# A change to a kernel

A Trainium2 kernel in Tile for eight cores. Each change is traced through the code before it is run; then its result is given, and at the end why.

## The inputs

From the reference program:

~~~python
kernel_name = 'mk_xattn_ffn_d2_seqx_r4_66ac8f'
~~~

The reference program's inputs, by name, type and shape, before any split over the cores:

~~~text
x: bfloat16 [2, 1024, 256]
ctx_1024: bfloat16 [2, 64, 256]
L0_xattn_W_q: bfloat16 [256, 256]
L0_xattn_W_k: bfloat16 [256, 256]
L0_xattn_W_v: bfloat16 [256, 256]
L0_xattn_W_fc: bfloat16 [256, 256]
L0_ffn_gate_w: bfloat16 [8, 256]
L0_ffn_experts_gate_up: bfloat16 [8, 704, 256]
L0_ffn_experts_down: bfloat16 [8, 256, 352]
L0_ffn_shared_gate_w: bfloat16 [704, 256]
L0_ffn_shared_up_w: bfloat16 [704, 256]
L0_ffn_shared_down_w: bfloat16 [256, 704]
L0_ffn_shared_expert_gate_w: bfloat16 [1, 256]
L1_xattn_Wq: bfloat16 [256, 256]
L1_xattn_bq: bfloat16 [256]
L1_xattn_Wk: bfloat16 [256, 256]
L1_xattn_bk: bfloat16 [256]
L1_xattn_Wv: bfloat16 [256, 256]
L1_xattn_bv: bfloat16 [256]
L1_xattn_Wo: bfloat16 [256, 256]
L1_xattn_bo: bfloat16 [256]
L1_ffn_Wr: bfloat16 [8, 256]
L1_ffn_A: bfloat16 [8, 64, 256]
L1_ffn_Bw: bfloat16 [8, 256, 64]
~~~

## The kernel

This version passes the check below.

~~~python
from concourse import mybir
import concourse.bass as bass
from concourse.masks import make_identity
AF = mybir.ActivationFunctionType
OP = mybir.AluOpType
BF = mybir.dt.bfloat16
F32 = mybir.dt.float32
AX = mybir.AxisListType
ET = mybir.EngineType
D = 256
E = 8
NI = 704
LNEXP = "natural_log_exp_and_others"
def input_shard_spec():
    return {
        "x": ("core_a", ("core_b", "hbm"), None),
        "ctx_1024": ("core_a", None, None),
    }
def kernel(tc, ins, outs):
    nc = tc.nc
    with (
        tc.sbuf_pool(name="w", bufs=1) as W,
        tc.sbuf_pool(name="t", bufs=2) as T,
        tc.psum_pool(name="big", bufs=5) as PB,
        tc.psum_pool(name="sm", bufs=2) as PS,
        tc.psum_pool(name="acc", bufs=1) as PA,
        tc.manual_schedule(engines={ET.PE, ET.Activation, ET.DVE, ET.Pool, ET.SP}),
    ):
        Kern(tc, ins, outs, W, T, PB, PS, PA).run()
class Kern:
    def __init__(self, tc, ins, outs, W, T, PB, PS, PA):
        self.tc, self.nc, self.ins, self.out = tc, tc.nc, ins, outs[0]
        self.W, self.T, self.PB, self.PS, self.PA = W, T, PB, PS, PA
    def sm(self, shape, dt=F32):
        return self.PS.tile(shape, dt, name="sm", tag="sm")
    def big(self, shape, dt=F32):
        return self.PB.tile(shape, dt, name="big", tag="b")
    def loads(self):
        nc, W, ins = self.nc, self.W, self.ins
        act, sp, pool, dve = nc.scalar, nc.sync, nc.gpsimd, nc.vector
        self.x0 = [W.tile([128, D], BF, name=f"x0_{t}") for t in range(2)]
        for t in range(2):
            act.dma_start(out=self.x0[t][:], in_=ins["x"][0, 128 * t:128 * t + 128, :])
        act.preload_act_table_set(LNEXP)
        self.ctxT = W.tile([128, 2, 64], BF, name="ctxT")
        sp.dma_start_transpose(out=self.ctxT[:], in_=ins["ctx_1024"][0])
        def wT(name, key):
            t = W.tile([128, 2, 256], BF, name=name)
            sp.dma_start_transpose(out=t[:], in_=ins[key][:, :])
            return t
        self.wk0 = wT("wk0", "L0_xattn_W_k")
        self.wq0 = wT("wq0", "L0_xattn_W_q")
        self.wv0 = wT("wv0", "L0_xattn_W_v")
        self.wo0 = wT("wo0", "L0_xattn_W_fc")
        self.warm = W.tile([128, 512], BF, name="warm")
        dve.memset(self.warm[:], 0.0)
        self.eps = W.tile([128, 1], F32, name="eps")
        dve.memset(self.eps[:], 1e-5)
        self.ident = W.tile([128, 128], BF, name="ident")
        make_identity(nc, self.ident[:])
        self.identf = W.tile([128, 128], F32, name="identf")
        make_identity(nc, self.identf[:])
        bsel = W.tile([128, 8, 2], F32, name="bsel")
        dve.memset(bsel[:], 0.0)
        dve.memset(bsel[0:1, 0:4, 0:1], 1.0)
        dve.memset(bsel[0:1, 4:8, 1:2], 1.0)
        self.e0 = W.tile([128, 2, 64], F32, name="e0")
        dve.tensor_copy(self.e0[:].unsqueeze(1), bsel[:, bass.ds(self.pid, 1), :].unsqueeze(3).broadcast_to([128, 1, 2, 64]))
        hm = W.tile([128, 8], BF, name="hmask")
        pool.memset(hm[:], 0.25)
        pool.affine_select(out=hm[:], in_=hm[:], compare_op=OP.is_ge, fill=0.0, base=0, pattern=[[-16, 8]], channel_multiplier=1)
        pool.affine_select(out=hm[:], in_=hm[:], compare_op=OP.is_ge, fill=0.0, base=15, pattern=[[16, 8]], channel_multiplier=-1)
        self.hm = hm
        self.mask2 = W.tile([128, 2], F32, name="mask2")
        dve.reduce_sum(self.mask2[:], hm[:].rearrange("p (j a) -> p a j", a=2), AX.X)
        self.sel4 = W.tile([128, 4], BF, name="sel4")
        dve.reduce_max(self.sel4[:], hm[:].rearrange("p (j a) -> p j a", a=2), AX.X)
        self.ones4 = W.tile([4, 1], BF, name="ones4")
        dve.memset(self.ones4[:], 1.0)
        self.vbd = []
        for l in range(2):
            vbd = W.tile([128, 8, 34], BF, name=f"vbd{l}")
            pool.memset(vbd[:], 0.0)
            pool.memset(vbd[0:64, :, 32:33], 1.0)
            pool.memset(vbd[64:128, :, 33:34], 1.0)
            self.vbd.append(vbd)
        gw = W.tile([9, 256], BF, name="gw")
        pool.dma_start(out=gw[0:8, :], in_=ins["L0_ffn_gate_w"][:, :])
        pool.dma_start(out=gw[8:9, :], in_=ins["L0_ffn_shared_expert_gate_w"][:, :])
        self.gw = gw
        self.sele = W.tile([128, 9 * 128], BF, name="sele")
        pool.memset(self.sele[:], 1.0)
        pool.affine_select(out=self.sele[:], in_=self.sele[:], compare_op=OP.is_ge, fill=0.0, base=0, pattern=[[1, 9 * 128]], channel_multiplier=-128)
        pool.affine_select(out=self.sele[:], in_=self.sele[:], compare_op=OP.is_ge, fill=0.0, base=127, pattern=[[-1, 9 * 128]], channel_multiplier=128)
        self.wTt = W.tile([128, 256], BF, name="wTt")
        dve.memset(self.wTt[:], 0.0)
        self.guT = W.tile([128, 2, E * NI], BF, name="guT")
        self.sgT = W.tile([128, 2, NI], BF, name="sgT")
        self.suT = W.tile([128, 2, NI], BF, name="suT")
        self.edT = [W.tile([128, 2, 512], BF, name=f"edT{i}") for i in range(4)]
        self.edL = [W.tile([128, 1, 1024], BF, name=f"edL{i}") for i in range(2)]
        self.sdT = W.tile([128, 5, 256], BF, name="sdT")
        self.sdL = W.tile([128, 1, 256], BF, name="sdL")
        gu_flat = ins["L0_ffn_experts_gate_up"].rearrange("e i f -> (e i) f")
        ed_flat = ins["L0_ffn_experts_down"].rearrange("e h i -> (e h) i")
        def gu(e, n):
            sp.dma_start_transpose(out=self.guT[:, :, e * NI:(e + n) * NI], in_=gu_flat[e * NI:(e + n) * NI, :])
        def ed(i):
            sp.dma_start_transpose(out=self.edT[i][:], in_=ed_flat[i * 512:(i + 1) * 512, 0:256])
        def edl(i):
            sp.dma_start_transpose(out=self.edL[i][:], in_=ed_flat[i * 1024:(i + 1) * 1024, 224:352])
        gu(0, 1), gu(1, 1), gu(2, 2), ed(0), edl(0), gu(4, 2), ed(1), gu(6, 2), ed(2)
        sp.dma_start_transpose(out=self.sgT[:], in_=ins["L0_ffn_shared_gate_w"][:, :])
        sp.dma_start_transpose(out=self.suT[:], in_=ins["L0_ffn_shared_up_w"][:, :])
        edl(1), ed(3)
        sp.dma_start_transpose(out=self.sdT[:], in_=ins["L0_ffn_shared_down_w"][:, 0:640])
        sp.dma_start_transpose(out=self.sdL[:], in_=ins["L0_ffn_shared_down_w"][:, 576:704])
    def loads1(self):
        nc, W, ins = self.nc, self.W, self.ins
        pool = nc.gpsimd
        def ld(name, shape, src):
            t = W.tile(shape, BF, name=name)
            pool.dma_start(out=t[:], in_=src)
            return t
        def wN(name, key):
            return ld(name, [128, 2, 256], ins[key][:, :].rearrange("(c p) o -> p c o", p=128))
        self.wk1 = wN("wk1", "L1_xattn_Wk")
        self.wv1 = wN("wv1", "L1_xattn_Wv")
        self.wq1 = wN("wq1", "L1_xattn_Wq")
        self.wo1 = wN("wo1", "L1_xattn_Wo")
        self.bq = ld("bq", [128, 2], ins["L1_xattn_bq"][:].rearrange("(c p) -> p c", p=128))
        self.bv = ld("bv", [128, 256], ins["L1_xattn_bv"][:].partition_broadcast(128))
        self.bo = ld("bo", [128, 256], ins["L1_xattn_bo"][:].partition_broadcast(128))
        self.wr = ld("wr", [8, 256], ins["L1_ffn_Wr"][:, :])
        self.An = ld("An", [128, 4, 256], ins["L1_ffn_A"].rearrange("(c e) r f -> (e r) c f", e=2))
        self.Bn = W.tile([128, 2, E, 64], BF, name="Bn")
        for c in range(2):
            pool.dma_start(out=self.Bn[:, c], in_=ins["L1_ffn_Bw"].rearrange("e (c p) r -> c p e r", p=128)[c])
        for i in range(2):
            pool.memset(self.edL[i][0:32], 0.0)
    def warmup(self, n):
        p = self.PA.tile([128, 512], F32, name="wrm", tag="acc")
        for _ in range(n):
            self.nc.tensor.matmul(p[:], self.warm[:, 0:128], self.warm[:], start=True, stop=True)
    def ctx_prep(self):
        dve, W = self.nc.vector, self.W
        ctxT = self.ctxT
        cm = W.tile([128, 2], F32, name="cm")
        dve.reduce_sum(cm[:], ctxT[:], AX.X)
        self.ctxc = W.tile([128, 2, 64], BF, name="ctxc")
        dve.scalar_tensor_tensor(self.ctxc[:], cm[:].unsqueeze(2).broadcast_to([128, 2, 64]), -1.0 / 64, ctxT[:], OP.mult, OP.add)
        self.ctxT2 = W.tile([128, 2, 2, 64], BF, name="ctxT2")
        dve.tensor_copy(self.ctxT2[:], ctxT[:].unsqueeze(2).broadcast_to([128, 2, 2, 64]))
    def ctx_k(self, l, wk):
        pe, dve = self.nc.tensor, self.nc.vector
        kp = self.sm([128, 2, 64])
        for c in range(2):
            for f in range(2):
                pe.matmul(kp[:, c], wk[:, f, 128 * c:128 * c + 128], self.ctxc[:, f, :], start=f == 0, stop=f == 1)
        kb = self.W.tile([128, 2, 2, 64], BF, name=f"kb{l}")
        dve.tensor_tensor(
            kb[:],
            kp[:].unsqueeze(2).broadcast_to([128, 2, 2, 64]),
            self.mask2[:].unsqueeze(1).unsqueeze(3).broadcast_to([128, 2, 2, 64]),
            OP.mult,
        )
        return kb
    def ctx_v(self, l, wv, bv):
        pe, dve, act = self.nc.tensor, self.nc.vector, self.nc.scalar
        vbd = self.vbd[l]
        vp = self.sm([128, 256])
        for f in range(2):
            pe.matmul(vp[:], self.ctxT2[:, f].rearrange("p a k -> p (a k)"), wv[:, f, :], start=f == 0, stop=f == 1)
        vv = vp[:].rearrange("p (t d) -> p t d", d=32)
        for a in range(2):
            r, cs = slice(64 * a, 64 * a + 64), slice(16 * a, 16 * a + 16)
            if bv is None:
                dve.tensor_copy(vbd[r, :, cs], vv[r, :, cs])
            else:
                bb = bv[:].rearrange("p (t d) -> p t d", d=32)
                dve.tensor_tensor(vbd[r, :, cs], vv[r, :, cs], bb[r, :, cs], OP.add)
        return vbd
    def ln_dve(self, S, x):
        dve, T = self.nc.vector, self.T
        S["x"] = x
        st = T.tile([128, 6], F32, name="st")
        S["mv"] = T.tile([128, 2], F32, name="mv")
        dve.bn_stats(st[:], x)
        dve.bn_aggr(S["mv"][:], st[:])
    def ln_act(self, S):
        act, T = self.nc.scalar, self.T
        ls = T.tile([128, 1], F32, name="ls")
        rs = S["rs"] = T.tile([128, 1], F32, name="rs", bufs=4)
        act.activation(ls[:], S["mv"][:, 1:2], AF.Ln, bias=self.eps[:])
        act.activation(rs[:], ls[:], AF.Exp, scale=-0.5)
    def ln_apply(self, S, name):
        xl = S["xl"] = self.T.tile([128, D], BF, name=name)
        self.nc.vector.tensor_scalar(xl[:], S["x"], S["mv"][:, 0:1], S["rs"][:], OP.subtract, OP.mult)
    def transpose2(self, x, name, eng):
        p = self.sm([128, 2, 128], BF)
        for c in range(2):
            self.nc.tensor.transpose(p[:, c], x[:, 128 * c:128 * c + 128], self.ident[:])
        o = self.T.tile([128, 2, 128], BF, name=name)
        eng(o[:], p[:])
        return o
    def at_q(self, S, wq, bq):
        pe = self.nc.tensor
        qp = self.sm([128, 2, 128])
        for c in range(2):
            for f in range(2):
                pe.matmul(qp[:, c], wq[:, f, 128 * c:128 * c + 128], S["xT"][:, f], start=f == 0, stop=f == 1)
        q = S["q"] = self.T.tile([128, 2, 128], BF, name="q")
        if bq is None:
            self.nc.vector.tensor_copy(q[:], qp[:])
        else:
            self.nc.vector.tensor_tensor(q[:], qp[:], bq[:].unsqueeze(2).broadcast_to([128, 2, 128]), OP.add)
    def at_s(self, S, kb):
        pe, act = self.nc.tensor, self.nc.scalar
        pT = S["pT"] = self.T.tile([128, 4, 2, 128], BF, name="pT")
        for j in range(4):
            r = slice(32 * j, 32 * j + 32)
            sT = self.big([128, 2, 128])
            for c in range(2):
                pe.matmul(sT[:, c], kb[r, c].rearrange("p a k -> p (a k)"), S["q"][r, c], start=True, stop=True)
            act.activation(pT[:, j], sT[:], AF.Exp)
    def bound_a(self, l, wq, bq):
        pe, dve, W = self.nc.tensor, self.nc.vector, self.W
        gp = self.sm([128, 2, 128])
        for c in range(2):
            for f in range(2):
                w = wq[:, f, 128 * c:128 * c + 128]
                pe.matmul(gp[:, c], w, w, start=f == 0, stop=f == 1)
        gm = self.gm = W.tile([128, 2, 128], BF, name=f"gm{l}")
        dve.tensor_tensor(
            gm[:].rearrange("p c (h d) -> p c h d", d=16),
            gp[:].rearrange("p c (h d) -> p c h d", d=16),
            self.hm[:].unsqueeze(1).unsqueeze(3).broadcast_to([128, 2, 8, 16]),
            OP.mult,
        )
        self.bsel = None
        if bq is not None:
            self.bsel = W.tile([128, 2, 4], BF, name=f"bsel{l}")
            dve.tensor_tensor(self.bsel[:], self.sel4[:].unsqueeze(1).broadcast_to([128, 2, 4]), bq[:].unsqueeze(2).broadcast_to([128, 2, 4]), OP.mult)
    def bound_b(self, l, kb):
        pe, dve, W = self.nc.tensor, self.nc.vector, self.W
        kf = kb[:].rearrange("p c a k -> p c (a k)")
        vp = self.sm([128, 2, 128])
        for c in range(2):
            pe.matmul(vp[:, c], self.gm[:, c], kf[:, c], start=True, stop=True)
        self.pr = W.tile([128, 2, 128], BF, name=f"pr{l}")
        dve.tensor_tensor(self.pr[:], vp[:], kf, OP.mult)
    def bound_c(self, l, kb):
        pe, dve, W = self.nc.tensor, self.nc.vector, self.W
        n = 1 if self.bsel is None else 2
        qd = self.sm([4, n, 256])
        pe.matmul(qd[:, 0], self.sel4[:], self.pr[:].rearrange("p c k -> p (c k)"), start=True, stop=True)
        mx = W.tile([4, 2], F32, name=f"mx{l}")
        if n == 2:
            for c in range(2):
                pe.matmul(qd[:, 1, 128 * c:128 * c + 128], self.bsel[:, c], kb[:, c].rearrange("p a k -> p (a k)"), start=True, stop=True)
        dve.reduce_max(mx[:, 0:1], qd[:, 0], AX.X)
        if n == 2:
            b2 = W.tile([4, 256], F32, name=f"b2{l}")
            self.nc.scalar.activation(b2[:], qd[:, 1], AF.Square)
            dve.reduce_max(mx[:, 1:2], b2[:], AX.X)
            dve.scalar_tensor_tensor(mx[:, 0:1], mx[:, 1:2], 32.0 / 8352.0, mx[:, 0:1], OP.mult, OP.add)
        over = self.over = W.tile([4, 1], BF, name=f"over{l}")
        dve.tensor_scalar(over[:], mx[:, 0:1], 6400.0 / 8352.0, None, OP.is_gt)
    def bound_d(self, l):
        pe, dve, W = self.nc.tensor, self.nc.vector, self.W
        cnt = self.sm([1, 1])
        pe.matmul(cnt[:], self.over[:], self.ones4[:], start=True, stop=True)
        fl = W.tile([1, 1], mybir.dt.int32, name=f"fl{l}")
        dve.tensor_copy(fl[:], cnt[:])
        self.fl = fl
    def load_flag(self):
        return self.nc.values_load(self.fl[0:1, 0:1], engines=[ET.PE, ET.Activation, ET.DVE], min_val=0, max_val=4)
    def at_safe(self, S, kb, vbd):
        pe, dve, act, T = self.nc.tensor, self.nc.vector, self.nc.scalar, self.T
        P = T.tile([128, 8, 128], BF, name="Psafe", bufs=1)
        for c in range(2):
            sp_ = self.big([128, 4, 128])
            for j in range(4):
                r = slice(32 * j, 32 * j + 32)
                pe.matmul(sp_[:, j], S["q"][r, c], kb[r, c].rearrange("p a k -> p (a k)"), start=True, stop=True)
            m = T.tile([128, 8], F32, name="msafe", bufs=1)
            dve.reduce_max(m[:], sp_[:].rearrange("p j (a k) -> p (j a) k", a=2), AX.X)
            d = T.tile([128, 8, 64], F32, name="dsafe", bufs=1)
            dve.tensor_tensor(d[:], sp_[:].rearrange("p j (a k) -> p (j a) k", a=2), m[:].unsqueeze(2).broadcast_to([128, 8, 64]), OP.subtract)
            act.activation(P[:, 4 * c:4 * c + 4].rearrange("p j k -> p (j k)"), d[:].rearrange("p h k -> p (h k)"), AF.Exp)
        for c in range(2):
            pp = self.big([128, 4, 128], BF)
            for j in range(4):
                pe.transpose(pp[:, j], P[:, 4 * c + j], self.ident[:])
            dve.tensor_copy(S["pT"][:, :, c], pp[:])
        o = S["o"]
        self.at_v(S, vbd, o)
    def at_v(self, S, vbd, o=None):
        pe, dve = self.nc.tensor, self.nc.vector
        np_ = self.sm([128, 8, 34])
        for j in range(4):
            for c in range(2):
                pe.matmul(np_[:, 4 * c + j], S["pT"][:, j, c], vbd[:, 4 * c + j], start=True, stop=True)
        rc = self.T.tile([128, 8, 2], F32, name="rc")
        dve.reciprocal(rc[:], np_[:, :, 32:34])
        if o is None:
            o = S["o"] = self.T.tile([128, D], BF, name="o")
        dve.tensor_tensor(
            o[:].rearrange("p (t a d) -> p t a d", a=2, d=16),
            np_[:, :, 0:32].rearrange("p t (a d) -> p t a d", d=16),
            rc[:].unsqueeze(3).broadcast_to([128, 8, 2, 16]),
            OP.mult,
        )
    def at_o(self, S, wo, res, name, dt=F32, x=None):
        pe, dve = self.nc.tensor, self.nc.vector
        fp = self.sm([128, D])
        for c in range(2):
            pe.matmul(fp[:], S["oT"][:, c], wo[:, c], start=c == 0, stop=c == 1)
        if x is None:
            x = self.W.tile([128, D], dt, name=name)
        dve.tensor_tensor(x[:], fp[:], res, OP.add)
        return x
    def router_prep(self):
        pe, dve, act, W = self.nc.tensor, self.nc.vector, self.nc.scalar, self.W
        gs = W.tile([9, 1], F32, name="gs")
        gcp = W.tile([9, 256], BF, name="gcp")
        act.activation(gcp[:], self.gw[:], AF.Copy, accum_out=gs[:])
        gc = W.tile([9, 256], F32, name="gc")
        dve.scalar_tensor_tensor(gc[:], gs[:].broadcast_to([9, 256]), -1.0 / D, self.gw[:], OP.mult, OP.add)
        self.gc = gc
    def router_prep2(self):
        pe, act, W, gc = self.nc.tensor, self.nc.scalar, self.W, self.gc
        gp = self.sm([128, 2, 16])
        for c in range(2):
            pe.transpose(gp[:, c, 0:9], gc[:, 128 * c:128 * c + 128], self.identf[0:9, 0:9])
        self.gT = W.tile([128, 2, 9], F32, name="gT")
        act.copy(self.gT[:], gp[:, :, 0:9])
    def router_t(self, S):
        p = self.sm([128, 2, 128])
        for c in range(2):
            self.nc.tensor.transpose(p[:, c], S["x1"][:, 128 * c:128 * c + 128], self.identf[:])
        S["x1Tp"] = p
    def router_tc(self, S):
        S["x1T"] = self.T.tile([128, 2, 128], F32, name="x1T")
        self.nc.scalar.copy(S["x1T"][:], S["x1Tp"][:])
    def router_mm(self, S, t):
        for f in range(2):
            self.nc.tensor.matmul(self.lp[:, t, 0:9], S["x1T"][:, f], self.gT[:, f], start=f == 0, stop=f == 1)
    def router_w(self, A, B):
        dve, act, T = self.nc.vector, self.nc.scalar, self.T
        lg = self.lg = T.tile([128, 2, 9], F32, name="lg")
        for t, S in ((0, A), (1, B)):
            dve.tensor_scalar(lg[:, t], self.lp[:, t, 0:9], S["rs"][:], None, OP.mult)
        m8 = T.tile([128, 2, 8], F32, name="m8")
        for t in range(2):
            dve.max(m8[:, t], lg[:, t, 0:8])
        d = T.tile([128, 2, 9], F32, name="dl")
        dve.tensor_copy(d[:, :, 8:9], lg[:, :, 8:9])
        dve.tensor_tensor(d[:, :, 0:8], lg[:, :, 0:8], m8[:, :, 0:1].broadcast_to([128, 2, 8]), OP.subtract)
        th = self.th = T.tile([128, 2, 9], F32, name="th")
        act.activation(th[:], d[:], AF.Tanh, scale=0.5)
        self.msk = T.tile([128, 2, 8], F32, name="msk")
        dve.tensor_tensor(self.msk[:], lg[:, :, 0:8], m8[:, :, 1:2].broadcast_to([128, 2, 8]), OP.is_ge)
    def router_w2(self, step):
        dve, T = self.nc.vector, self.T
        if step == 1:
            dve.tensor_tensor(self.w9[:, :, 0:8], self.e2[:], self.rc[:].unsqueeze(2).broadcast_to([128, 2, 8]), OP.mult)
            return
        th = self.th
        w9 = self.w9 = T.tile([128, 2, 9], BF, name="w9")
        a = T.tile([128, 2, 8], F32, name="ra")
        dve.tensor_scalar(a[:], th[:, :, 0:8], -1.0, 1.0, OP.mult, OP.add)
        dve.tensor_scalar(w9[:, :, 8:9], th[:, :, 8:9], 0.5, 0.5, OP.mult, OP.add)
        r = T.tile([128, 2, 8], F32, name="rr")
        dve.reciprocal(r[:], a[:])
        ex = T.tile([128, 2, 8], F32, name="ex")
        dve.scalar_tensor_tensor(ex[:], th[:, :, 0:8], 1.0, r[:], OP.add, OP.mult)
        sm = T.tile([128, 2], F32, name="smx")
        dve.reduce_sum(sm[:], ex[:], AX.X)
        e2 = T.tile([128, 2, 8], F32, name="e2")
        dve.tensor_tensor(e2[:], ex[:], self.msk[:], OP.mult)
        rc = T.tile([128, 2], F32, name="rcx")
        dve.reciprocal(rc[:], sm[:])
        self.e2, self.rc = e2, rc
    def router_b(self, k):
        pe, act = self.nc.tensor, self.nc.scalar
        if k == 0:
            wp = self.sm([9, 2, 128], BF)
            for t in range(2):
                pe.transpose(wp[:, t], self.w9[:, t], self.ident[:])
            act.copy(self.wTt[0:9], wp[:].rearrange("p t n -> p (t n)"))
            self.wB = self.W.tile([128, 9, 2, 128], BF, name="wB")
        n = 1 if k == 4 else 2
        bp = self.sm([128, 2, 256])
        for j in range(n):
            e = 2 * k + j
            pe.matmul(bp[:, j], self.sele[:, 128 * e:128 * e + 128], self.wTt[:], start=True, stop=True)
        act.copy(self.wB[:, 2 * k:2 * k + n].rearrange("p e t n -> p e (t n)"), bp[:, 0:n])
    def gu(self, S, g):
        self.gu_mm(S, g)
        self.gu_h(S, g)
    def gu_mm(self, S, g):
        pe, dve, act, T = self.nc.tensor, self.nc.vector, self.nc.scalar, self.T
        offs, soffs = [0, 128, 224], [0, 128, 256, 384, 512, 576]
        gps, ups = self.big([128, 3, 128]), self.big([128, 3, 128])
        for dst, up in ((gps, 0), (ups, 1)):
            for j in range(3):
                for f in range(2):
                    if g < 8:
                        o = g * NI + up * 352 + offs[j]
                        lw = self.guT[:, f, o:o + 128]
                    else:
                        o = soffs[3 * (g - 8) + j]
                        lw = (self.suT if up else self.sgT)[:, f, o:o + 128]
                    pe.matmul(dst[:, j], lw, S["x2T"][:, f], start=f == 0, stop=f == 1)
        sg = T.tile([128, 3, 128], BF, name="sg", bufs=4)
        act.activation(sg[:], gps[:], AF.Silu)
        S["gu", g] = sg, ups
    def gu_h(self, S, g):
        sg, ups = S.pop(("gu", g))
        hu = self.T.tile([128, 3, 128], BF, name="hu", bufs=8)
        dve = self.nc.vector
        dve.tensor_tensor(hu[:], sg[:], ups[:], OP.mult)
        S["hu", g] = hu
    def hw(self, S, g, eng):
        e = min(g, 8)
        hu = S.pop(("hu", g))
        eng.tensor_tensor(S["hT"][:, 3 * g:3 * g + 3], hu[:], self.wB[:, e:e + 1, S["t"]].broadcast_to([128, 3, 128]), OP.mult)
    def down(self, S, lo, hi):
        for i in range(lo, hi):
            g, j = divmod(i, 3)
            lh = S["hT"][:, i]
            if g < 8:
                c = slice(256 * (g % 2), 256 * (g % 2) + 256)
                rhs = self.edT[g // 2][:, j, c] if j < 2 else self.edL[g // 4][:, 0, 256 * (g % 4):256 * (g % 4) + 256]
            elif i < 29:
                rhs = self.sdT[:, i - 24]
            else:
                rhs, lh = self.sdL[64:128, 0], S["hT"][64:128, i]
            self.nc.tensor.matmul(S["acc"][:], lh, rhs, start=i == 0, stop=i == 29)
    def l1_prep(self, step):
        pe, dve, act, pool, W = self.nc.tensor, self.nc.vector, self.nc.scalar, self.nc.gpsimd, self.W
        if step == 0:
            self.kb1 = self.ctx_k(1, self.wk1)
            self.ctx_v(1, self.wv1, self.bv)
        elif step in (1, 2):
            if step == 1:
                self.BT = W.tile([128, 4, 256], BF, name="BT")
            bp = self.sm([128, 2, 256], BF)
            for c in range(2):
                for j in range(2):
                    e = 4 * (step - 1) + 2 * j
                    pe.transpose(bp[:, j, 128 * c:128 * c + 128], self.Bn[:, c, e:e + 2].rearrange("p e r -> p (e r)"), self.ident[:])
            act.copy(self.BT[:, 2 * step - 2:2 * step], bp[:])
        elif step == 30:
            self.sA = W.tile([128, 4], F32, name="sA")
            self.scr = W.tile([128, 256], BF, name="scr")
            for j in range(2):
                act.activation(self.scr[:], self.An[:, j], AF.Copy, accum_out=self.sA[:, j:j + 1])
        elif step == 31:
            sA, scr = self.sA, self.scr
            for j in range(2, 4):
                act.activation(scr[:], self.An[:, j], AF.Copy, accum_out=sA[:, j:j + 1])
            self.Ac = W.tile([128, 4, 256], BF, name="Ac")
            nA = W.tile([128, 4], F32, name="nA")
            pool.tensor_scalar(nA[:], sA[:], -1.0 / D, None, OP.mult)
            pool.tensor_tensor(self.Ac[:], self.An[:], nA[:].unsqueeze(2).broadcast_to([128, 4, 256]), OP.add)
            sw = W.tile([8, 1], F32, name="sw")
            act.activation(scr[0:8], self.wr[:], AF.Copy, accum_out=sw[:])
            nw = W.tile([8, 1], F32, name="nw")
            pool.tensor_scalar(nw[:], sw[:], -1.0 / D, None, OP.mult)
            self.wrc = W.tile([8, 256], F32, name="wrc")
            pool.tensor_tensor(self.wrc[:], self.wr[:], nw[:].broadcast_to([8, 256]), OP.add)
        elif step == 4:
            rp = self.sm([128, 2, 8])
            for c in range(2):
                pe.transpose(rp[:, c], self.wrc[:, 128 * c:128 * c + 128], self.identf[0:8, 0:8])
            self.wrT = W.tile([128, 2, 8], BF, name="wrT")
            act.copy(self.wrT[:], rp[:])
    def run(self):
        nc, tc, W, T = self.nc, self.tc, self.W, self.T
        pe, dve, act, pool, sp = nc.tensor, nc.vector, nc.scalar, nc.gpsimd, nc.sync
        self.pid = dve.partition_id()
        A, B = {"t": 0}, {"t": 1}
        TT = ((0, A), (1, B))
        self.loads()
        self.warmup(6)
        for t, S in TT:
            self.ln_dve(S, self.x0[t][:])
            self.ln_act(S)
        self.ctx_prep()
        for t, S in TT:
            self.ln_apply(S, "xl")
        A["xT"] = self.transpose2(A["xl"], "xT", act.copy)
        kb0 = self.ctx_k(0, self.wk0)
        B["xT"] = self.transpose2(B["xl"], "xT", act.copy)
        self.at_q(A, self.wq0, None)
        self.at_q(B, self.wq0, None)
        self.at_s(A, kb0)
        self.bound_a(0, self.wq0, None)
        self.router_prep()
        self.ctx_v(0, self.wv0, None)
        self.bound_b(0, kb0)
        self.at_s(B, kb0)
        self.bound_c(0, kb0)
        self.at_v(A, self.vbd[0])
        self.bound_d(0)
        self.at_v(B, self.vbd[0])
        flag0 = self.load_flag()
        for t, S in TT:
            S["oT"] = self.transpose2(S["o"], "oT", act.copy)
        for t, S in TT:
            S["x1"] = self.at_o(S, self.wo0, self.x0[t][:], f"x1_{t}")
        self.router_prep2()
        with tc.If(flag0 != 0):
            for t, S in TT:
                self.at_safe(S, kb0, self.vbd[0])
                S["oT"] = self.transpose2(S["o"], "oT", act.copy)
                self.at_o(S, self.wo0, self.x0[t][:], None, x=S["x1"])
        for t, S in TT:
            self.router_t(S)
            self.ln_dve(S, S["x1"][:])
        self.warmup(1)
        self.lp = self.sm([128, 2, 16])
        self.router_tc(A)
        self.ln_act(A)
        self.router_tc(B)
        self.ln_act(B)
        act.preload_act_table_set("silu_and_others")
        for t, S in TT:
            self.ln_apply(S, "xl")
        for t, S in TT:
            self.router_mm(S, t)
            S["x2T"] = self.transpose2(S["xl"], f"x2T{t}", dve.tensor_copy)
            S["hT"] = W.tile([128, 30, 128], BF, name=f"hT{t}")
        self.router_w(A, B)
        self.gu_mm(A, 0)
        self.gu_mm(B, 0)
        self.router_w2(0)
        self.gu_h(A, 0)
        self.router_w2(1)
        self.gu_h(B, 0)
        self.gu(A, 1)
        self.router_b(0)
        self.gu(B, 1)
        self.router_b(1)
        self.gu(A, 2)
        self.hw(A, 0, dve)
        self.router_b(2)
        self.hw(B, 0, dve)
        self.gu(B, 2)
        self.hw(A, 1, dve)
        self.router_b(3)
        self.gu(A, 3)
        self.hw(B, 1, dve)
        self.hw(A, 2, dve)
        self.router_b(4)
        self.gu(B, 3)
        self.loads1()
        A["acc"] = self.PA.tile([128, D], F32, name="accA", tag="acc")
        self.hw(B, 2, dve)
        for g in range(4, 9):
            self.down(A, 3 * (g - 4), 3 * (g - 3))
            self.gu(A, g)
            self.hw(A, g - 1, dve)
            if g == 8:
                self.down(A, 15, 18)
                self.gu(A, 9)
                self.hw(A, 8, dve)
                self.down(A, 18, 21)
            self.gu(B, g)
            self.hw(B, g - 1, pool if g < 8 else dve)
            if g == 8:
                self.hw(A, 9, dve)
            if g == 4:
                self.l1_prep(0)
                self.l1_prep(30)
            elif g == 5:
                self.bound_a(1, self.wq1, self.bq)
                self.l1_prep(31)
            elif g == 6:
                self.bound_b(1, self.kb1)
                self.l1_prep(1)
            elif g == 7:
                self.bound_c(1, self.kb1)
                self.l1_prep(2)
            else:
                self.bound_d(1)
        self.down(A, 21, 27)
        self.gu(B, 9)
        act.preload_act_table_set(LNEXP)
        self.hw(B, 8, dve)
        self.down(A, 27, 30)
        B["acc"] = self.big([128, D])
        def x2(S):
            x = S["x2"] = T.tile([128, D], F32, name="x2")
            dve.tensor_tensor(x[:], S["acc"][:], S["x1"][:], OP.add)
            xb = S["x2b"] = T.tile([128, D], F32, name="x2b")
            pool.tensor_tensor(xb[:], x[:], self.bo[:], OP.add)
            self.ln_dve(S, x[:])
        def resid(S):
            k = T.tile([128, 2], F32, name="k3")
            dve.tensor_scalar(k[:, 0:1], S["rs"][:], 1.0, None, OP.add)
            dve.tensor_scalar(k[:, 1:2], S["mv"][:, 0:1], S["rs"][:], -1.0, OP.mult, OP.mult)
            r = S["r"] = T.tile([128, D], F32, name="r")
            dve.tensor_scalar(r[:], S["x3"][:], k[:, 0:1], k[:, 1:2], OP.mult, OP.add)
        x2(A)
        self.ln_act(A)
        flag1 = self.load_flag()
        self.hw(B, 9, dve)
        self.ln_apply(A, "xl")
        self.down(B, 0, 12)
        A["xT"] = self.transpose2(A["xl"], "xT", act.copy)
        self.l1_prep(4)
        self.down(B, 12, 16)
        self.at_q(A, self.wq1, self.bq)
        self.down(B, 16, 20)
        self.at_s(A, self.kb1)
        self.down(B, 20, 28)
        self.at_v(A, self.vbd[1])
        with tc.If(flag1 != 0):
            self.at_safe(A, self.kb1, self.vbd[1])
        self.down(B, 28, 30)
        x2(B)
        A["oT"] = self.transpose2(A["o"], "oT", act.copy)
        self.ln_act(B)
        A["x3"] = self.at_o(A, self.wo1, A["x2b"][:], "x3_0", BF)
        rsB = B["rs"]
        self.ln_dve(A, A["x3"][:])
        self.ln_apply(B, "xl")
        A["x3T"] = self.transpose2(A["x3"], "x3T0", act.copy)
        self.ln_act(A)
        lp = self.sm([128, 8])
        for f in range(2):
            pe.matmul(lp[:], A["x3T"][:, f], self.wrT[:, f], start=f == 0, stop=f == 1)
        B["xT"] = self.transpose2(B["xl"], "xT", act.copy)
        lg = T.tile([128, 8], F32, name="lg1")
        dve.tensor_scalar(lg[:], lp[:], A["rs"][:], None, OP.mult)
        m8 = T.tile([128, 8], F32, name="m81")
        dve.max(m8[:], lg[:])
        nm = T.tile([128, 1], F32, name="nm1")
        dve.tensor_scalar(nm[:], m8[:, 0:1], -1.0, None, OP.mult)
        ex = T.tile([128, 8], F32, name="ex1")
        act.activation(ex[:], lg[:], AF.Exp, bias=nm[:])
        self.at_q(B, self.wq1, self.bq)
        sm = T.tile([128, 1], F32, name="sm1")
        ee = T.tile([128, 8], F32, name="ee1")
        dve.scalar_tensor_tensor(ee[:], lg[:], m8[:, 1:2], ex[:], OP.is_ge, OP.mult, accum_out=sm[:])
        rs = T.tile([128, 1], F32, name="rs1")
        dve.reciprocal(rs[:], sm[:])
        G = W.tile([128, 8], F32, name="G")
        Gall = W.tile([128, 8, 8], F32, name="Gall")
        dve.tensor_scalar(G[:], ee[:], rs[:], None, OP.mult)
        with tc.collective(replica_groups=[list(range(8))], shared_outs=[Gall[:]], sems=1) as cc:
            (recv,) = cc.sems
            cc.remote_dma_broadcast_einops(Gall[:], G[:], remote_sem=recv, repeat="R p f -> S p R f")
            cc.wait_inc(recv, 16, acquire=[Gall[:]])
        self.at_s(B, self.kb1)
        resid(A)
        self.at_v(B, self.vbd[1])
        with tc.If(flag1 != 0):
            self.at_safe(B, self.kb1, self.vbd[1])
        gcol = self.sm([128, 4])
        for a in range(2):
            for i in range(2):
                pe.matmul(gcol[64 * a:64 * a + 64], self.e0[:, i, 0:64], Gall[:, 4 * i, a:8:2], start=i == 0, stop=i == 1)
        gcs = W.tile([128, 4], F32, name="gcs")
        dve.tensor_copy(gcs[:], gcol[:])
        B["oT"] = self.transpose2(B["o"], "oT", act.copy)
        gB = W.tile([128, 4, 256], BF, name="gB")
        for j in range(4):
            dve.tensor_scalar(gB[:, j], self.BT[:, j], gcs[:, j:j + 1], None, OP.mult)
        wp_ = [self.big([128, 256]) for c in range(2)]
        for j in range(2):
            for c in range(2):
                pe.matmul(wp_[c][:], self.Ac[:, j, 128 * c:128 * c + 128], gB[:, j], start=j == 0, stop=j == 3)
        B["x3"] = self.at_o(B, self.wo1, B["x2b"][:], "x3_1", BF)
        for j in range(2, 4):
            for c in range(2):
                pe.matmul(wp_[c][:], self.Ac[:, j, 128 * c:128 * c + 128], gB[:, j], start=j == 0, stop=j == 3)
        weff = W.tile([128, 2, 256], BF, name="weff")
        for c in range(2):
            act.copy(weff[:, c], wp_[c][:])
        self.ln_dve(B, B["x3"][:])
        B["x3T"] = self.transpose2(B["x3"], "x3T1", act.copy)
        self.ln_act(B)
        every = [W.tile([128, 8, 256], BF, name=f"every{t}") for t in range(2)]
        y = [W.tile([128, D], BF, name=f"y{t}") for t in range(2)]
        with tc.collective(replica_groups=[list(range(8))], shared_outs=[e[:] for e in every], sems=2) as cc:
            for t, S in TT:
                yp = self.sm([128, D])
                for f in range(2):
                    pe.matmul(yp[:], S["x3T"][:, f], weff[:, f], start=f == 0, stop=f == 1)
                if t == 1:
                    resid(B)
                dve.scalar_tensor_tensor(y[t][:], yp[:], S["rs"][:], S["r"][:], OP.mult, OP.add)
                cc.remote_dma_broadcast_einops(every[t][:], y[t][:], remote_sem=cc.sems[t], repeat="R p f -> S p R f")
            for t in range(2):
                cc.wait_inc(cc.sems[t], 16, acquire=[every[t][:]])
        of = self.out[:, :, :].rearrange("b n d -> (b n) d").rearrange("(r t p) d -> p r t d", t=2, p=128)
        for t in range(2):
            sp.dma_start(out=of[:, :, t], in_=every[t][:])
~~~

## The check

Each version is built for the chip and then run in the instruction-level simulator with its race detector on. The run must end, and the outputs must be finite and agree with the reference within bounds. A version can fail by a data race, a semaphore race, a deadlock, NaN or inf, wrong values, a read of memory that it has not written, or a refusal by the build. The simulator fills memory that was never written with NaN and refuses most reads of bytes that still belong to an earlier tile. Tile gives a tile its slot at its first write; tiles of one tag take their slots in the order in which the code first writes them, while other ready work may be reordered; a deadlock over slots is found when the kernel is built.

## Change 1, to the kernel above

~~~diff
--- before.py
+++ after.py
@@ -277,22 +277,23 @@
         return self.nc.values_load(self.fl[0:1, 0:1], engines=[ET.PE, ET.Activation, ET.DVE], min_val=0, max_val=4)
     def at_safe(self, S, kb, vbd):
         pe, dve, act, T = self.nc.tensor, self.nc.vector, self.nc.scalar, self.T
-        P = T.tile([128, 8, 128], BF, name="Psafe", bufs=1)
-        for c in range(2):
-            sp_ = self.big([128, 4, 128])
-            for j in range(4):
-                r = slice(32 * j, 32 * j + 32)
-                pe.matmul(sp_[:, j], S["q"][r, c], kb[r, c].rearrange("p a k -> p (a k)"), start=True, stop=True)
-            m = T.tile([128, 8], F32, name="msafe", bufs=1)
-            dve.reduce_max(m[:], sp_[:].rearrange("p j (a k) -> p (j a) k", a=2), AX.X)
-            d = T.tile([128, 8, 64], F32, name="dsafe", bufs=1)
-            dve.tensor_tensor(d[:], sp_[:].rearrange("p j (a k) -> p (j a) k", a=2), m[:].unsqueeze(2).broadcast_to([128, 8, 64]), OP.subtract)
-            act.activation(P[:, 4 * c:4 * c + 4].rearrange("p j k -> p (j k)"), d[:].rearrange("p h k -> p (h k)"), AF.Exp)
-        for c in range(2):
-            pp = self.big([128, 4, 128], BF)
-            for j in range(4):
-                pe.transpose(pp[:, j], P[:, 4 * c + j], self.ident[:])
-            dve.tensor_copy(S["pT"][:, :, c], pp[:])
+        sps = [self.big([128, 2, 128]) for _ in range(2)]
+        pp = self.big([128, 2, 128], BF)
+        for j in range(4):
+            r = slice(32 * j, 32 * j + 32)
+            sp_ = sps[j % 2]
+            for c in range(2):
+                pe.matmul(sp_[:, c], S["q"][r, c], kb[r, c].rearrange("p a k -> p (a k)"), start=True, stop=True)
+            heads = sp_[:].rearrange("p c (a k) -> p (c a) k", a=2)
+            m = T.tile([128, 4], F32, name="msafe", bufs=1)
+            dve.reduce_max(m[:], heads, AX.X)
+            d = T.tile([128, 4, 64], F32, name="dsafe", bufs=1)
+            dve.tensor_tensor(d[:], heads, m[:].unsqueeze(2).broadcast_to([128, 4, 64]), OP.subtract)
+            P = T.tile([128, 2, 128], BF, name="Psafe", bufs=1)
+            act.activation(P[:].rearrange("p c k -> p (c k)"), d[:].rearrange("p h k -> p (h k)"), AF.Exp)
+            for c in range(2):
+                pe.transpose(pp[:, c], P[:, c], self.ident[:])
+            dve.tensor_copy(S["pT"][:, j], pp[:])
         o = S["o"]
         self.at_v(S, vbd, o)
     def at_v(self, S, vbd, o=None):
~~~

### Trace

1. The diff has one hunk, the first part of `at_safe`.
 - `sps` is two `self.big([128, 2, 128])` F32 tiles and `pp` is one `[128, 2, 128]` BF tile, all tag `b` in PSUM (5 slots). They replace two `sp_` and two `pp` tiles made one per `c`.
 - The outer loop now runs over `j` (4 trips), with `sp_ = sps[j % 2]`; each trip covers both `c`.
 - `msafe` becomes `[128, 4]`, `dsafe` `[128, 4, 64]` and `Psafe` `[128, 2, 128]`, each with `bufs=1` and a fresh tile per trip.
 - The copy writes `S["pT"][:, j]` instead of `S["pT"][:, :, c]`.
 - The tail `o = S["o"]` and `self.at_v(S, vbd, o)` is unchanged.

2. Shapes and indices. `S["q"][r, c]` is 32 partitions by 128 queries; `kb[r, c]` flattened is 32 by 128 with index `(a k)`. The product is [128 queries, 128], which fits `sp_[:, c]`. `heads` merges `c` (step 128) with `a` (step 64) to give [128, 4, 64], a uniform step of 64. `m` is [128, 4] and its broadcast is [128, 4, 64], matching `d`. The activation sends 256 elements of `d` to 256 of `P`, in the order c, a, k on both sides. `P[:, c]` is then [query, (a k)].

3. Does the transposed result land where the second `at_v` reads it? The transpose makes `pp[:, c]` = [(a k), query]. The copy places it at `pT[:, j, c]`. `at_v` reads `S["pT"][:, j, c]` against `vbd[:, 4 * c + j]`. For j=0 the copy fills both c of slice 0; for j=2, slice 2; for j=3, slice 3. The removed code put `P[:, 4c+j]` at `pT[:, j, c]`, computed from the same `q[r, c]` and `kb[r, c]`. All eight slices are covered by four trips, and the maximum is still taken per query and head over 64 keys. The values are the same.

4. Reuse of `sps[0]`. At j=0 the PE writes both halves and DVE reads them in `reduce_max` and `tensor_tensor`. At j=2 the PE writes the same tile again. Can that write overtake the j=0 reads? It is the same tile object, so Tile records a write-after-read edge from both DVE instructions to the j=2 matmuls and emits the wait. There is also a chain: the j=0 transposes sit earlier on the PE and wait for `P`, which waits for `d`, which DVE writes in the last read of `sps[0]`. Trip j=3 on `sps[1]` follows the same path from j=1. The reads are ordered.

5. Row tiles. The Trainium skill's PSUM page states that two TensorE writes from different row tiles into one bank at the same time collide. Matmuls at partitions 32j occupy row tile j. Within a trip both matmuls use the same row tile and one bank. j=0 and j=1 go to separate tiles, hence separate banks, since PSUM tiles are padded to a bank. j=0 and j=2 do share a bank, but the j=2 write waits until DVE has read the finished j=0 result, as step 4 shows. The new layout never leaves two row tiles in flight on one bank.

6. Does `start=True` at c=1 harm c=0? It clears written-bits over the bank, not data, and c=0 is a finished single-matmul group that nothing accumulates on. The c=0 data stays. The clear is harmless.

7. Reuse of `pp`. Trip j's transposes write `pp[:, 0]` and `pp[:, 1]`; DVE copies the whole tile. Trip j+1's transposes overwrite it. The write-after-read edge from the DVE copy holds them back, and the copy's read-after-write edge covers both transposes. All 256 columns are written before each copy, so no unwritten byte is read. Transposed BF output lands in a BF tile: each half has unit step, even length and a 256-byte offset, so the pairs of 2-byte elements are aligned words. Different engines on `pp`'s bank are serialised by those edges.

8. The `bufs=1` tiles. Order per trip on DVE: max, subtract, copy to `pT`. Order on PE: two matmuls, two transposes. Order on ACT: one Exp. At j=1, `m` is rewritten after the j=0 subtract, earlier on DVE, which read it, with the release wait in place. `d` at j=1 waits for Exp at j=0. `P` at j=1 waits for the j=0 transposes. Could these form a cycle? Trip 0 goes matmul, max, subtract, Exp, transpose, copy; every wait in trip 1 points to an instruction of trip 0 or an earlier one of trip 1. The same holds for j=3 against j=2. The second call (`B`) waits only on the end of `A`. No cycle arises.

9. Slots of tag `b`. The first writes come in the order `sps[0]`, `pp`, `sps[1]`; all three are live together, against at most two before. In layer 0 the eight `at_s` tiles are released by their Exp activations, ahead of the `If`, so three of five slots suffice for `A`. `B` takes two free slots and a released one. In layer 1, for `A`, `B["acc"]` is live, its first write being in `self.down(B, 0, 12)` and its last reader `x2(B)` after the `If`. That is one plus three, four of five. The four `at_s(A)` tiles fill the rest beforehand, but their Exp reads precede the branch. For `B` in layer 1, `x2(B)` has read the accumulator, and the `wp_` tiles are first written only after the branch. A fourth or fifth slot is always obtainable.

10. `at_v` inside `at_safe` still takes one `sm` tile, as it did. `pT` is rewritten by DVE after the first `at_v` matmuls read it; the edge from PE to DVE is on the tile's access history, with four copies instead of two. The later `at_v` matmuls read all four slices and wait for those copies.

11. Operand rules. The DVE subtract has one PSUM input (`heads`) and one SBUF input (`m`), which the PSUM page allows. Exp reads SBUF and writes SBUF. The transpose input, identity and output are all BF. The F32 score tile is 1 KiB and `pp` 512 B, inside one bank each. The SBUF tiles of the safe path all shrink. Nothing here invites a refusal.

12. Weighing. The riskiest new access is the j=2 matmul into `sps[0]`, which changes row tile on a bank still in use by its tile; it is closed by the DVE reads of `sp_` in the j=0 `reduce_max` and `tensor_tensor`, backed by the j=0 transposes ahead of it on PE. The second risk, three live `b` tiles beside `B["acc"]`, fits in five. The forecast is that the version passes.

Verdict before the run: it passes the check (chance of passing: 94 in 100).

### Result

The version passed the check.

## Why change 1 passed

A near version deadlocked:

~~~text
concourse.bass_interp.DeadlockException: Deadlock detected!
Tile big_1252 (needed by I-1251, BassTileConditionalBlock from kernel.py::621) is waiting for a slot of tag 'b' of pool 'big' (bufs=5); only 1 of that tag's slots is held (by big_1148), but this control-flow block can't start until as many are free as its body uses.
If the tiles on a line above must be live at the same time, raise bufs= for their tag or give some of them another tag.
Core 0, ins I-1316, InstMatmult from kernel.py::440 deadlocked waiting for instruction I-1251, BassTileConditionalBlock from kernel.py::621 to start in instruction I-1316
[cut]
~~~

From that version to this one:

~~~diff
--- before.py
+++ after.py
@@ -278,7 +278,9 @@
     def at_safe(self, S, kb, vbd):
         pe, dve, act, T = self.nc.tensor, self.nc.vector, self.nc.scalar, self.T
+        sps = [self.big([128, 2, 128]) for _ in range(2)]
+        pp = self.big([128, 2, 128], BF)
         for j in range(4):
             r = slice(32 * j, 32 * j + 32)
-            sp_ = self.big([128, 2, 128])
+            sp_ = sps[j % 2]
             for c in range(2):
                 pe.matmul(sp_[:, c], S["q"][r, c], kb[r, c].rearrange("p a k -> p (a k)"), start=True, stop=True)
@@ -290,5 +292,4 @@
             P = T.tile([128, 2, 128], BF, name="Psafe", bufs=1)
             act.activation(P[:].rearrange("p c k -> p (c k)"), d[:].rearrange("p h k -> p (h k)"), AF.Exp)
-            pp = self.big([128, 2, 128], BF)
             for c in range(2):
                 pe.transpose(pp[:, c], P[:, c], self.ident[:])
~~~

The likeliest break was the slot budget of tag `b` at layer 1's `with tc.If(flag1 != 0):` around `at_safe(A, ...)`. `B["acc"] = self.big([128, D])` is first written in `self.down(B, 0, 12)` and last read in `x2(B)`, after that block. So one of `bufs=5` slots stays held and four are free.

The rule comes from the message: a control-flow block cannot start until as many slots are free as its body uses. Here the body makes three: two from `sps = [self.big([128, 2, 128]) for _ in range(2)]` and one `pp`. The kernel before the change made four, which also fits.

The near version called `self.big` for `sp_` and again for `pp` in each of four `j` trips, eight tiles. Its message reports one slot held, by `big_1148`; it does not name the tile's source, but `B["acc"]` is the only tag `b` tile written before that block and still in use after it. That slot is freed only by `x2(B)`, behind the block that waits for it. Counting the need up to the five slots that exist is an inference: layer 0's block has six tiles in this version, sixteen in the near one, and passes here with nothing held.

Sharing two score tiles is sound because the j=2 matmuls into `sps[0]` wait for the j=0 `reduce_max` and `tensor_tensor`.

The trace in hindsight. The forecast was right. Step 9 decided it: it found `B["acc"]` live across layer 1's first branch and counted one plus three, four of five. It reasoned from tiles live at one time and did not state that the whole body's slots must be free before the block starts; its layer 0 account, with B taking slots as they free, rests on a slot-by-slot view, while that body counts six tiles. Step 12 ranked this risk second, behind the j=2 write into `sps[0]`. The pass settles the doubt over slots, which is a matter of the build. The text does not show whether the run took either branch, so the reuse of `sps` and `pp` rests on the trace's ordering argument; the chip was not run.

To carry over. When a change adds pool tiles inside a `tc.If` body, count all tiles of each tag that the body makes, up to that tag's `bufs=` (the inferred cap), against the slots left free by tiles live across the branch, rather than only the tiles live at one moment.
